# A change to a kernel

A Trainium2 kernel in raw Bass. Each change is traced through the code before it is run; then its result is given, and at the end why.

## The inputs

From the reference program:

~~~python
kernel_name = 'mk_xattn_ffn_d1_seqx_r4_3fc444'
~~~

The reference program's inputs, by name, type and shape:

~~~text
x: float32 [128, 128, 256]
ctx_1024: float32 [128, 128, 256]
L0_xattn_Wq: float32 [256, 256]
L0_xattn_Wk: float32 [256, 256]
L0_xattn_Wv: float32 [256, 256]
L0_xattn_lambda_q1: float32 [8]
L0_xattn_lambda_q2: float32 [8]
L0_xattn_lambda_k1: float32 [8]
L0_xattn_lambda_k2: float32 [8]
L0_ffn_gate_w: float32 [16, 256]
L0_ffn_w_gate: float32 [16, 256, 128]
L0_ffn_w_up: float32 [16, 256, 128]
L0_ffn_w_down: float32 [16, 128, 256]
L0_ffn_ws_gate: float32 [256, 128]
L0_ffn_ws_up: float32 [256, 128]
L0_ffn_ws_down: float32 [128, 256]
~~~

## The kernel

This version passes the check below. Parts that the changes do not touch are left out, as marked.

~~~python
from contextlib import ExitStack
import concourse.bass as bass
from concourse import mybir
ALU = mybir.AluOpType
ACT = mybir.ActivationFunctionType
AX = mybir.AxisListType
F32 = mybir.dt.float32
BF16 = mybir.dt.bfloat16
F32R = mybir.dt.float32r
U32 = mybir.dt.uint32
I32 = mybir.dt.int32
P = 128
# ... lines 13 to 15 left out
ROWS = 48
# ... lines 17 to 19 left out
SLOT = 32
# ... lines 21 to 23 left out
TOPK = 2
COMBINE_AT = (8, 13)
TURN_AT = (7, 12, 15)
class Step:
    def __init__(self, k, off, unroll=2):
        self.k, self.off, self.unroll = k, off, unroll
    def plus(self, n):
        return Step(self.k, self.off + n, self.unroll)
    def idx(self):
        return self.off if self.k is None else self.k * self.unroll + self.off
    def par(self):
        return self.off % 2
    def pair(self):
        return Step(self.k, self.off // 2, self.unroll // 2)
    def is_in(self, lo, hi):
        return self.k is not None or lo <= self.off < hi
def program(nc, x, ctxT, lq1, lk1, lq2, lk2, wqT, wkT, wvT, gate_wT, w_gu, w_dn, ws_gu, ws_dn, out):
    NB, _, D = x.shape
    NS = NB // 2
    T = NB * P
    E = gate_wT.shape[-1]
    NT = T // P + E
    E2 = TOPK * E
    REG = T + 2 * P
    N_FIRST = E // 2 * REG
# ... lines 49 to 52 left out
    SW = 2 * P
    HID = w_dn.shape[0]
    VW = 2 * HEADS * SLOT
    RW = D + 4
# ... lines 57 to 59 left out
    RING = 16
# ... lines 61 to 64 left out
    rows_dram = [nc.dram_tensor(f"rows_dram{k}", (N_FIRST, RW), F32, kind="Internal").ap() for k in range(TOPK)]
    sums_dram = nc.dram_tensor("sums_dram", (N_FIRST, D), F32, kind="Internal").ap()
    base_dram = nc.dram_tensor("base_dram", (N_FIRST, D), F32, kind="Internal").ap()
    out_rows = out.rearrange("b p d -> (b p) d")
    with ExitStack() as st:
        def sb(name, shape, dt=F32):
            return st.enter_context(nc.sbuf_tensor(name, shape, dt))
        def ps(name):
            return st.enter_context(nc.psum_tensor(name, [P, 512], F32))
        def sem(name):
            return st.enter_context(nc.semaphore(name))
# ... lines 76 to 119 left out
        rowt = [sb(f"rowt{i}", [P, 2, RW]) for i in range(2)]
# ... lines 121 to 129 left out
        ident = sb("ident", [P, P])
# ... lines 131 to 140 left out
        ez = sb("ez", [P, 2 * E, 2])
        ez1 = sb("ez1", [P, 2 * E])
        score = sb("score", [P, 2, E])
        top = sb("top", [P, 2, 8])
# ... lines 145 to 183 stand in the diff
        hid_T = [v_sb[0][:, i * P:(i + 1) * P] for i in range(4)]
        d_w, d_x, d_c, d_we = sem("d_w"), sem("d_x"), sem("d_c"), sem("d_we")
        a_wh, v_wl, v_x, a_ch, g_cl = sem("a_wh"), sem("v_wl"), sem("v_x"), sem("a_ch"), sem("g_cl")
        d_res = [sem(f"d_res{i}") for i in range(2)]
        d_qw, d_kw = sem("d_qw"), sem("d_kw")
        d_stk = [[sem(f"d_stk{u}{h}") for h in range(2)] for u in range(2)]
# ... lines 190 to 204 stand in the diff
        p_su, p_sd = sem("p_su"), sem("p_sd")
        a_x, a_v, a_q, a_sh = sem("a_x"), sem("a_v"), sem("a_q"), sem("a_sh")
        a_k, a_n1, a_n2 = sem("a_k"), sem("a_n1"), sem("a_n2")
        a_h, a_e, a_mT, a_exp, a_lam = sem("a_h"), sem("a_e"), sem("a_mT"), sem("a_exp"), sem("a_lam")
        v_q, v_red, v_mx, v_s1, v_s2 = sem("v_q"), sem("v_red"), sem("v_mx"), sem("v_s1"), sem("v_s2")
        v_mxa, v_ps, v_zero, v_sg, v_sh = sem("v_mxa"), sem("v_ps"), sem("v_zero"), sem("v_sg"), sem("v_sh")
        v_bs, v_rl, v_cb, v_b1, v_b2, v_lam = sem("v_bs"), sem("v_rl"), sem("v_cb"), sem("v_b1"), sem("v_b2"), sem("v_lam")
        v_rt, v_hot, v_pf, v_pos, v_next = sem("v_rt"), sem("v_hot"), sem("v_pf"), sem("v_pos"), sem("v_next")
        g_set, a_qb, g_qs, g_kr, a_kb, g_ks = (sem("g_set"), sem("a_qb"), sem("g_qs"), sem("g_kr"), sem("a_kb"),
                                               sem("g_ks"))
        g_mxa, g_mx = sem("g_mxa"), sem("g_mx")
        g_att, g_x2, g_r1, g_r2, g_nb1, g_nb2 = (sem("g_att"), sem("g_x2"), sem("g_r1"), sem("g_r2"), sem("g_nb1"),
# ... lines 217 to 223 stand in the diff
        PW_Q, PW_K = len(Q_RUNS) * 16, len(K_RUNS) * 16
# ... lines 225 to 231 stand in the diff
            if s.k is None:
                v = inc * s.off + j
                if last is not None:
                    v = min(v, inc * last)
                if v > 0:
                    eng.wait_ge(sem, v)
            else:
                eng.wait_ge(sem, s.k * (s.unroll * inc) + (inc * s.off + j))
                if plain or eng.engine in (mybir.EngineType.SP, mybir.EngineType.Pool):
                    eng.sem_inc(passed, 1)
        def wait_par(eng, sems, inc, s, before=0):
# ... lines 243 to 247 left out
            else:
                eng.wait_ge(sems[s.off % ring], s.k * (inc * s.unroll // ring) + v)
                if eng.engine in (mybir.EngineType.SP, mybir.EngineType.Pool):
                    eng.sem_inc(passed, 1)
        def pipeline(eng, body, first, lo, hi, end, unroll):
            for it in range(first, lo):
                body(Step(None, it))
            with eng.Fori(0, (hi - lo) // unroll) as k:
                for off in range(unroll):
                    body(Step(k, lo + off, unroll))
            for it in range(hi, end):
                body(Step(None, it))
        def steps(eng, body):
            pipeline(eng, body, first, lo, hi, end, 2)
        N_ALL = TOPK * NT
# ... lines 263 to 269 stand in the diff
            with eng.Fori(0, (MID[0] - 32) // TURN) as k:
                for off in range(TURN):
                    body(Step(k, 32 + off, TURN))
            for j in range(*MID):
                body(Step(None, j))
            with eng.Fori(0, (LAST - MID[1]) // TURN) as k:
                for off in range(TURN):
                    body(Step(k, MID[1] + off, TURN))
            for j in range(LAST, N_ALL + 2):
                body(Step(None, j))
# ... lines 280 to 289 stand in the diff
        block = st.enter_context(nc.Block())
        @block.sync
        def _(sp):
            sp.dma_start(x_in[:, :, :], x_g[0]).then_inc(d_x, 16)
            sp.dma_start(c_in[:, :, :], ctxT[0]).then_inc(d_c, 16)
            for n, src in enumerate((wqT, wkT, wvT)):
# ... lines 296 to 313 left out
            def put_max(s, u):
                wait(sp, a_mT, 2, s, u + 1)
                for h in range(2):
                    row = 64 * h + ROWS
                    sp.dma_start(q_st[s.par()][row:row + 2, u, :, :],
                                 mxT[u][2 * SHH * h:2 * SHH * (h + 1), :]).then_inc(d_m[u], 16)
            def step(it):
# ... lines 321 to 352 left out
                if b.is_in(0, NS):
                    wait(sp, g_x2, 4, it, 0)
                    sp.dma_start(x_res[1 - p][:, :, :],
                                 x_g[bass.ds(b.idx(), 1)].rearrange("g p u d -> (g p) u d")).then_inc(d_res[1 - p], 16)
                if xs.plus(1).is_in(1, NS):
                    wait(sp, a_n1, 2, xs, 2)
                    sp.dma_start(x_in[:, :, :],
                                 x_g[bass.ds(xs.plus(1).idx(), 1)].rearrange("g p u d -> (g p) u d")).then_inc(d_x, 16)
                if it.k is None and 0 <= it.off < lo:
                    e = slice(it.off * E // lo, (it.off + 1) * E // lo)
# ... lines 363 to 375 stand in the diff
            def first_row(t):
                if (t.k is None, t.off) not in held:
                    held[t.k is None, t.off] = load(sp, row_tab[0:1, bass.ds(t.idx(), 1)], N_FIRST - P)
                return held[t.k is None, t.off]
            def tile(j):
# ... lines 381 to 395 stand in the diff
                    r = first_row(t)
                    sp.dma_start(part[t.off % RING][:, :],
                                 (base_dram, sums_dram)[t.off // NT][bass.ds(r, P), :]).then_inc(d_part[t.off % RING], 16)
            tiles(sp, tile)
            for i in range(RING):
                sp.wait_ge(d_eo[i], 16 * (N_ALL // RING))
        @block.tensor
        def _(pe):
            pe.wait_ge(d_w, 16 * N_W)
            pe.wait_ge(g_set, SETUP)
            pe.wait_ge(v_wl, N_SPLIT)
            M0, M1 = ms_ps
            OT, TO = o_ps
# ... lines 409 to 418 left out
            def both(it, b, k, do_c, do_b):
# ... lines 420 to 426 left out
                for i in range(CHUNK):
                    if do_b:
                        mm = maxima(b, k, i)
                        if i == CHUNK - 1:
                            mm.then_inc(p_mx, 1)
                    if do_c:
                        mm = scores(it, k, i)
# ... lines 434 to 469 left out
            def project(n, src, bank, m):
                for h in range(DK):
                    mm = product(bank[:, m * SW:(m + 1) * SW], [w[:, n, h, m * P:(m + 1) * P] for w in (w_hi, w_lo)],
                                 [c[:, h, :] for c in src], h == 0, h == DK - 1)
                return mm
            def value(s, u):
                for h in range(DK):
                    mm = product(M0[:, u * SW:(u + 1) * SW], [c[s.par()][:, h, u * P:(u + 1) * P] for c in (c_hi, c_lo)],
                                 [w[:, 2, h, :] for w in (w_hi, w_lo)], h == 0, h == DK - 1)
                return mm
            def gate_up(k):
                for h in range(DK):
                    mm = pe.matmul(M1[:, k * SW:(k + 1) * SW], ws_gu_sb[:, h, k * HID:(k + 1) * HID], h2T[:, h, :],
                                   start=(h == 0), stop=(h == DK - 1))
                return mm
            def logits():
                for u in range(2):
                    for h in range(DK):
                        mm = pe.matmul(M0[:, u * E:(u + 1) * E], h2T[:, h, u * P:(u + 1) * P], gw_sb[:, h, :],
                                       start=(h == 0), stop=(h == DK - 1))
                return mm
            def clear(it, bank, n):
                a, b, d, r = it.plus(3), it.plus(1), it.plus(-1), it.plus(-2)
                users = {"M0": (((a_v, 1, b, 1),), ((a_e, 1, r, 1),), ((v_base, 1, r, 1),), ((v_pf, 1, r, 1),),
                                ((a_k, 2, a, 2),)),
                         "M1": (((v_x, 1, a, 1),), ((v_sh, 1, r, 1),), ((v_q, 1, a, 1),), ((a_h, 1, d, 1),)),
                         "TO": (((a_mT, 2, it, 2),), ((v_cb, 4, d, 4),), ((v_cb, 4, it, 1),),
                                ((a_mT, 2, b, 1),), ((v_cb, 4, it, 2),), ((v_cb, 4, it, 3),))}[bank]
                for i, user in enumerate(users):
                    if it.k is None or i == (n - 1) % len(users):
                        for sem, inc, s, j in user:
                            wait(pe, sem, inc, s, j if i < n else j - inc, last=NS)
            def side(it, k):
                a, b, d, r = it.plus(3), it.plus(1), it.plus(-1), it.plus(-2)
                do_a, do_b, do_c, do_d, do_r = (s.is_in(0, NS) for s in (a, b, it, d, r))
# ... lines 505 to 508 left out
                if k in (1, 2) and do_b:
                    if k == 1:
                        clear(it, "M0", 0)
                    mm = value(b, k - 1)
                    if k == 2:
                        mm.then_inc(p_v, 1)
# ... lines 515 to 530 stand in the diff
                if k in TURN_AT and do_c:
                    h = TURN_AT.index(k)
                    clear(it, "TO", (2, 4, 5)[h])
                    turn_out(it, h)
                if k in (8, 9) and do_r:
# ... lines 536 to 539 left out
                    mm = pe.matmul(M0[:, u * D:(u + 1) * D], sh_h[:, u * P:(u + 1) * P], ws_dn_sb[:, :], start=True, stop=True)
                    if k == 9:
                        mm.then_inc(p_sd, 1)
                if k in (9, 10) and do_a:
# ... lines 544 to 546 left out
                    mm = project(0, (x_hi, x_lo), M1, k - 9)
# ... lines 548 to 558 left out
                if k in (13, 14) and do_a:
# ... lines 560 to 562 left out
                    mm = project(1, (c_hi[a.par()], c_lo[a.par()]), M0, k - 13)
                    if k == 14:
                        mm.then_inc(p_k, 1)
                if k == 13 and do_d:
                    clear(it, "M1", 3)
                    wait(pe, a_n2, 2, d, 2)
                    for u in range(2):
                        for h in range(DK):
                            mm = pe.transpose(M1[:, h * SW + u * P:h * SW + (u + 1) * P],
                                              rowt[d.par()][:, u, h * P:(h + 1) * P], ident[:, :])
                    mm.then_inc(p_hT, 1)
            def step(it):
                b, d = it.plus(1), it.plus(-1)
                for k in range(NCH):
                    cur, prev = it.is_in(0, NS), k < 2 and d.is_in(0, NS)
                    if cur or prev or k >= 2:
                        if it.is_in(0, NS + (1 if k < 2 else 0)):
                            wait(pe, a_exp, NCH, it, k - 1)
                    both(it, b, k, cur, b.is_in(0, NS))
                    if k == 1 and prev:
                        attend(d, NCH - 2)
                    elif k % 2 and k > 1 and cur:
# ... lines 585 to 610 stand in the diff
            pe.wait_ge(a_o, 4 * NS)
            pe.wait_ge(v_row, 2)
            pe.wait_ge(d_we, 16 * 2 * lo)
# ... lines 614 to 618 left out
            def tile(j):
                t = j.plus(2)
                up = expert_of(t) if t.is_in(0, N_ALL) else None
                t = j.plus(-2)
                down = expert_of(t) if t.is_in(0, N_ALL) else None
                t = j.plus(4)
                if t.is_in(0, N_ALL):
                    wait_par(pe, d_row, 16, t)
                    wait(pe, a_tp, 1, t, -1)
                    for h in range(DK):
                        mm = pe.transpose(tp_ps[t.off % 2][:, h * P:(h + 1) * P], tok[t.off % RING][:, h * P:(h + 1) * P],
                                          ident[:, :])
                    mm.then_inc(p_tp, 1)
                t = j.plus(2)
                if t.is_in(0, N_ALL):
                    wait(pe, a_tp, 1, t, 1)
                    wait(pe, v_hid, 1, t, -1)
                    for h in range(DK):
                        mm = pe.matmul(gu_ps[t.off % 2][:, 0:2 * HID], rows_T[t.off % 4][:, h * P:(h + 1) * P],
                                       w_gu_sb[:, bass.ds(up, 1), h, :].rearrange("p e n -> p (e n)"), start=(h == 0),
                                       stop=(h == DK - 1))
                    mm.then_inc(p_gu, 1)
                t = j
                if t.is_in(0, N_ALL):
                    wait(pe, v_hid, 1, t, 1)
                    wait(pe, a_hT, 1, t, -1)
                    pe.transpose(hp_ps[t.off % 2][:, 0:P], hid[t.off % 4][:, :], ident[:, :]).then_inc(p_hp, 1)
                t = j.plus(-2)
                if t.is_in(0, N_ALL):
                    wait(pe, a_hT, 1, t, 1)
                    wait(pe, v_res, 1, t, -1)
                    pe.matmul(eo_ps[t.off % 2][:, 0:D], hid_T[t.off % 4][:, :],
                              w_dn_sb[:, bass.ds(down, 1), :].rearrange("p e n -> p (e n)"), start=True,
                              stop=True).then_inc(p_eo, 1)
            tiles(pe, tile)
        @block.scalar
        def _(act):
            M0, M1 = ms_ps
            TO = o_ps[1]
# ... lines 658 to 677 left out
                nc.scalar.activation(*halves[0], ACT.Copy)
                nc.scalar.activation(*halves[1], ACT.Identity, scale=lam_col[:, 0:1]).then_inc(a_o, 1)
# ... lines 680 to 685 stand in the diff
                        wait(act, p_pv, NCH, it, k - 3)
                        nc.scalar.activation(prob[k % 4][:, :], st_ps[k % 2][:, :], ACT.Exp,
                                             scale=float(HALF) ** -0.5).then_inc(a_exp, 1)
                    if k == 0 and do_a:
                        wait(act, p_xT, 1, a, 1)
                        wait(act, p_q, 1, a)
                        nc.scalar.activation(rnd(x_hi[:, :, :]), M1[:, :], ACT.Copy).then_inc(a_x, 1)
# ... lines 693 to 739 left out
                    if k == 14 and do_d:
                        wait(act, p_hT, 1, d, 1)
                        wait(act, p_lg, 1, d)
                        wait(act, p_su, 1, d)
                        nc.scalar.activation(h2T[:, :, :], M1[:, :], ACT.Copy).then_inc(a_h, 1)
                    if k == 15 and do_a:
                        wait(act, p_k, 1, a, 1)
                        wait(act, d_kw, PW_K, a)
                        wait(act, g_kr, 1, a)
# ... lines 749 to 756 stand in the diff
                    wait(act, p_tp, 1, t, 1)
                    wait(act, p_gu, 1, t, -3)
                    nc.scalar.activation(rows_T[t.off % 4][:, :], tp_ps[t.off % 2][:, 0:D], ACT.Copy).then_inc(a_tp, 1)
                t = j.plus(2)
                if t.is_in(0, N_ALL):
                    wait(act, p_gu, 1, t, 1)
                    wait(act, v_hid, 1, t, -3)
                    nc.scalar.activation(gate[t.off % 4][:, :], gu_ps[t.off % 2][:, 0:HID], ACT.Silu).then_inc(a_gate, 1)
                t = j
                if t.is_in(0, N_ALL):
# ... lines 767 to 780 stand in the diff
            M0, M1 = ms_ps
            TO = o_ps[1]
# ... lines 783 to 787 left out
            v.tensor_tensor(lam_p[:, :, :], lam_in[:, 0:2, :], lam_in[:, 2:4, :], ALU.mult).then_inc(v_lam, 1)
            dve.wait_ge(v_lam, 1)
            v.tensor_reduce(lam_s[:, :], lam_p[:, :, :], AX.X, ALU.add).then_inc(v_lam, 1)
# ... lines 791 to 873 left out
            def choice(s):
                wait(dve, v_rt, RT, s, 6)
                v.tensor_tensor(hot[:, :, :, :], iota_e[:, :].unsqueeze(1).unsqueeze(1).to_broadcast([P, 2, TOPK, E]),
                                topi[:, :, 0:TOPK].unsqueeze(3).to_broadcast([P, 2, TOPK, E]),
# ... lines 878 to 898 stand in the diff
                v.scalar_tensor_tensor(row[:, :, C_W:C_W + TOPK], top[:, :, 0:TOPK], ROUTE_SCALE,
                                       part.unsqueeze(2).to_broadcast([P, 2, TOPK]), ALU.mult,
                                       ALU.mult).then_inc(v_pf, 1)
            def positions(s):
                wait(dve, v_ps, 3, s, 3)
                wait_par(dve, d_scat, SCAT, s.plus(-2))
                wait_par(dve, d_base, BASES, s.plus(-2))
# ... lines 906 to 910 left out
            def step(it):
                a, b, d, xs, r = it.plus(3), it.plus(1), it.plus(-1), it.plus(4), it.plus(-2)
                do_a, do_b, do_c, do_d, do_xs, do_r = (s.is_in(0, NS) for s in (a, b, it, d, xs, r))
# ... lines 914 to 946 left out
            n_tab = [0]
            def tab(ins):
                ins.then_inc(v_tab, 1)
# ... lines 950 to 992 stand in the diff
                    wait(dve, a_gate, 1, t, 1)
                    wait(dve, p_hp, 1, t, -3)
                    v.tensor_tensor(hid[t.off % 4][:, :], gate[t.off % 4][:, :], gu_ps[t.off % 2][:, HID:2 * HID],
                                    ALU.mult).then_inc(v_hid, 1)
                t = j.plus(-2)
                if t.is_in(0, N_ALL):
                    wait(dve, p_eo, 1, t, 1)
                    wait_par(dve, d_part, 16, t)
                    sums, weight = part[t.off % RING], tok[t.off % RING][:, C_W + t.off // NT:C_W + t.off // NT + 1]
                    v.scalar_tensor_tensor(sums, eo_ps[t.off % 2][:, 0:D], weight, sums, ALU.mult,
                                           ALU.add).then_inc(v_res, 1)
            tiles(dve, tile)
        @block.gpsimd
        def _(gp):
            g = nc.gpsimd
# ... lines 1008 to 1015 stand in the diff
            for m, fill in ((ident, 1.0), (identb, 1.0)):
                g.affine_select(out=m[:, :], in_=m[:, :], compare_op=ALU.not_equal, fill=fill, base=0,
# ... lines 1018 to 1054 stand in the diff
                wait(gp, g_ve, 1, s, 1)
                g.tensor_tensor(mv[:, :, 1], ve_n[:, :], neghalf[:, :], ALU.pow).then_inc(g_r, 1)
                wait(gp, g_r, 1, s, 1)
                for u in range(2):
                    g.tensor_scalar(nb[:, u:u + 1], mv[:, u, 0:1], mv[:, u, 1:2], -1.0, ALU.mult,
                                    ALU.mult).then_inc(g_nb, 1)
            def first_maxima(s):
                wait(gp, v_red, NCH, s, NCH // 2)
                wait(gp, p_mT, 2, s, -1)
                g.tensor_copy(mxp[:, 0, :, 0, :], mx[:, 0, :].rearrange("p (h j) -> p h j", h=2)).then_inc(g_mxa, 1)
                wait(gp, g_mxa, 1, s, 1)
# ... lines 1066 to 1076 left out
            def residual(s, h):
# ... lines 1078 to 1081 left out
                two = o_sc[h % 2][:, :, :].rearrange("p (g two h) d -> p g two (h d)", g=2, two=2)
# ... lines 1083 to 1085 left out
                if h == 0:
                    wait_par(gp, d_res, 16, s)
                    wait(gp, v_base, 1, s.plus(-1))
                    wait(gp, a_n2, 2, s.plus(-1))
                g.tensor_tensor(x2[p][:, u, m * P:(m + 1) * P].rearrange("p (h d) -> p h d", d=DH), att[:, :, :],
                                x_res[p][:, u, m * P:(m + 1) * P].rearrange("p (h d) -> p h d", d=DH),
                                ALU.add).then_inc(g_x2, 1)
            def numbers(s):
                if s.k is not None or s.off >= 2:
                    wait_par(gp, d_scat, SCAT, s.plus(-2))
                    ids = rowt[s.par()].bitcast(U32)[:, :, C_TOK]
# ... lines 1097 to 1104 stand in the diff
                                     base_t[p][:, u, :], None).then_inc(d_base[p], 16)
            def step(it):
                a, b, k2, d, xs, r = it.plus(3), it.plus(1), it.plus(2), it.plus(-1), it.plus(4), it.plus(-2)
                do_a, do_b, do_k, do_c, do_d, do_xs, do_r = (s.is_in(0, NS) for s in (a, b, k2, it, d, xs, r))
# ... lines 1109 to 1117 left out
                    residual(d, 3)
                if do_a:
# ... lines 1120 to 1131 stand in the diff
                if do_c:
                    residual(it, 0)
                if do_a:
                    split(a, q_rest, qp, a_qb, g_qs)
                if do_r:
                    wait(gp, v_pos, 1, r, 1)
                    wait(gp, v_next, 1, r, 1)
# ... lines 1139 to 1155 stand in the diff
                    sums, row = part[t.off % RING], tok[t.off % RING].bitcast(U32)
                    wait(gp, v_res, 1, t, 1)
                    if t.off < NT:
                        g.indirect_dma_start(sums_dram[:, :], bass.IndirectOffsetOnAxis(
                            ap=row[:, C_NEXT:C_NEXT + 1], axis=0), sums, None,
                            bounds_check=N_FIRST - 1, oob_is_err=False).then_inc(d_eo[t.off % RING], 16)
                    else:
                        g.indirect_dma_start(out_rows, bass.IndirectOffsetOnAxis(
                            ap=row[:, C_TOK:C_TOK + 1], axis=0), sums, None,
                            bounds_check=T - 1, oob_is_err=False).then_inc(d_eo[t.off % RING], 16)
# ... lines 1166 to 1203 left out
~~~

## The check

Each version is built for the chip and then run in the instruction-level simulator with its race detector on. The run must end, and the outputs must be finite and agree with the reference within bounds. A version can fail by a data race, a semaphore race, a deadlock, NaN or inf, wrong values, a read of memory that it has not written, or a refusal by the build. The simulator fills memory that was never written with NaN and refuses most reads of bytes that still belong to an earlier tile.

## Change 1, to the kernel above

~~~diff
--- before.py
+++ after.py
@@ -145,39 +145,23 @@
         topi = sb("topi", [P, 2, 8], U32)
         hot = sb("hot", [P, 2, TOPK, E], BF16)
         no_row = sb("no_row", [P, RW])
-        base = sb("base", [P, 2, E2])
-        pb = sb("pb", [P, 2, E2])
+        base = sb("base", [P, 2, TOPK, E + 1])
         hotp = sb("hotp", [P, 2, TOPK, E])
         posi = [sb(f"posi{i}", [P, 2, TOPK], U32) for i in range(2)]
-        first_pos = sb("first_pos", [P, E2])
-        sign = sb("sign", [P, E2])
-        count = sb("count", [P, E2])
-        upto = sb("upto", [E2, E2])
-        tiles_i = sb("tiles_i", [P, E2], I32)
-        tiles_s = sb("tiles_s", [P, E2], I32)
-        tiles_f = sb("tiles_f", [P, E2])
-        turn_r = sb("turn_r", [P, E2])
-        far_r = sb("far_r", [P, E2])
-        stood = sb("stood", [E2, 3])
-        tiles_n, turns, far = stood[:, 0:1], stood[:, 1:2], stood[:, 2:3]
-        last_t = sb("last_t", [E2, 1])
-        twice = sb("twice", [E2, 1])
-        of_k = sb("of_k", [E2, TOPK])
-        jump = sb("jump", [E2, 1])
-        turn_k = sb("turn_k", [E2, TOPK])
-        jump_k = sb("jump_k", [E2, TOPK])
-        iota_t = sb("iota_t", [E2, NT])
-        tile_row = sb("tile_row", [1, NT])
-        past = sb("past", [E2, NT])
+        first_q = sb("first_q", [P, TOPK, E])
+        tiles_i = sb("tiles_i", [P, TOPK, E], I32)
+        tiles_s = sb("tiles_s", [P, TOPK, E], I32)
+        ends = [sb(f"ends{i}", [P, TOPK, E // 2 + E]) for i in range(2)]
+        starts = sb("starts", [P, TOPK, E])
+        tile_no = sb("tile_no", [P, 2])
+        tile_q = sb("tile_q", [P, 2])
+        past = sb("past", [P, 2, TOPK, E + 1])
+        vals = sb("vals", [P, TOPK, 3, E + 1])
+        of_tile = sb("of_tile", [P, 2, TOPK * 3, E + 1])
+        found = sb("found", [P, 2, TOPK, 3])
+        tile_r = sb("tile_r", [P, 2, TOPK])
         expert_tab = sb("expert_tab", [1, TOPK * NT], I32)
-        row_f = sb("row_f", [1, TOPK * NT])
-        row_g = sb("row_g", [1, TOPK * NT])
-        over = sb("over", [1, TOPK * NT])
-        row_d = sb("row_d", [1, TOPK * NT])
         row_tab = sb("row_tab", [1, TOPK * NT], I32)
-        pad_e = sb("pad_e", [1, E2])
-        pad_f = sb("pad_f", [1, E2])
-        pad_tab = sb("pad_tab", [1, E2], I32)
         rows_T = [prob[i // 2][:, i % 2 * DK * P:(i % 2 + 1) * DK * P] for i in range(4)]
         gate = [prob[2][:, i * HID:(i + 1) * HID] for i in range(4)]
         hid = [prob[3][:, i * HID:(i + 1) * HID] for i in range(4)]
@@ -190,15 +174,14 @@
         d_m = [sem(f"d_m{i}") for i in range(2)]
         d_scat = [sem(f"d_scat{i}") for i in range(2)]
         d_base = [sem(f"d_base{i}") for i in range(2)]
-        d_padb = sem("d_padb")
-        d_pad = [sem(f"d_pad{k}") for k in range(TOPK)]
+        d_late, d_pad = sem("d_late"), sem("d_pad")
         d_row = [sem(f"d_row{i}") for i in range(RING)]
         d_part = [sem(f"d_part{i}") for i in range(RING)]
         d_eo = [sem(f"d_eo{i}") for i in range(RING)]
-        v_tab, p_tab, v_row, v_pad = sem("v_tab"), sem("p_tab"), sem("v_row"), sem("v_pad")
+        v_tab, p_tab, v_row = sem("v_tab"), sem("p_tab"), sem("v_row")
         p_tp, a_tp, p_gu, a_gate, v_hid = sem("p_tp"), sem("a_tp"), sem("p_gu"), sem("a_gate"), sem("v_hid")
         p_hp, a_hT, p_eo, v_res = sem("p_hp"), sem("a_hT"), sem("p_eo"), sem("v_res")
-        g_ones, g_tok = sem("g_ones"), sem("g_tok")
+        g_ones, g_tok, g_tab = sem("g_ones"), sem("g_tok"), sem("g_tab")
         p_xT, p_v, p_q, p_k = sem("p_xT"), sem("p_v"), sem("p_q"), sem("p_k")
         p_hT, p_lg, p_pf, p_mT = sem("p_hT"), sem("p_lg"), sem("p_pf"), sem("p_mT")
         p_st, p_pv, p_mx, p_o, a_o = sem("p_st"), sem("p_pv"), sem("p_mx"), sem("p_o"), sem("a_o")
@@ -217,7 +200,7 @@
                                                  sem("g_nb2"))
         v_base, g_ve1, g_ve2 = sem("v_base"), sem("g_ve1"), sem("g_ve2")
         passed = sem("passed")
-        SETUP = 29
+        SETUP = 18
         N_W = 10
         N_SPLIT = 3
         Q_RUNS, K_RUNS = ((0, 0, 3), (3, 0, 2), (5, 0, 1)), ((0, 0, 2), (2, 0, 2), (4, 0, 1), (5, 2, 1))
@@ -225,7 +208,7 @@
         STK = 2 * 16
         MR = 2 * 16
         SCAT, BASES = 4 * 16, 2 * 16
-        TAB_COUNT, TAB_TILES, TAB_PAST = 3, 7, 15
+        TABS, IN_TAB = 16, 15
         RT = 9
         first, lo, hi, end = -4, 4, NS - 6, NS + 3
         def wait(eng, sem, inc, s, j=0, last=None, plain=False):
@@ -263,7 +246,7 @@
         MID = NT - 16, NT + 16
         TURN = 48
         LAST = MID[1] + (N_ALL - 10 - MID[1]) // TURN * TURN
-        assert (MID[0] - 32) // TURN * (TURN // 6) == E and (MID[0] - 32) % TURN == 0
+        assert (MID[0] - 32) % TURN == 0
         def tiles(eng, body):
             for j in range(-10, 32):
                 body(Step(None, j))
@@ -280,10 +263,8 @@
         def load(eng, entry, most):
             return nc.values_load(entry, engines=(eng.engine,), min_val=0, max_val=most,
                                   skip_runtime_bounds_check_because="VectorE clamps the tables' entries")
-        def pad_rows(eng, lo, hi):
-            for e in range(lo, hi):
-                r = load(eng, pad_tab[0:1, e:e + 1], N_FIRST - P)
-                eng.dma_start(rows_dram[0][bass.ds(r, P), :], no_row[:, :]).then_inc(d_pad[0], 16)
+        def pads(rows, g0):
+            return rows.rearrange("(g r) w -> r g w", r=REG)[g0:g0 + P]
         def rnd(ap):
             return ap.bitcast(F32R)
         split_w = [(w_in[:, n, :, :], w_hi[:, n, :, :], w_lo[:, n, :, :]) for n in range(3)]
@@ -363,13 +344,11 @@
                     sp.dma_start(w_gu_sb[:, e], w_gu[:, e]).then_inc(d_we, 16)
                     sp.dma_start(w_dn_sb[:, e, :], w_dn[:, e]).then_inc(d_we, 16)
             steps(sp, step)
-            sp.wait_ge(v_pad, 1)
-            pad_rows(sp, 0, E // 2)
-            sp.wait_ge(d_pad[0], 16 * E)
+            sp.wait_ge(d_pad, 16 * 8)
             for i in range(2):
-                sp.wait_ge(d_scat[i], SCAT * (NS // 2))
+                sp.wait_ge(d_scat[i], SCAT * (NS // 2) - 2 * 16 * i)
                 sp.wait_ge(d_base[i], BASES * (NS // 2))
-            sp.wait_ge(v_row, 2)
+            sp.wait_ge(v_row, 1)
             sp.wait_ge(p_st, NCH * NS)
             sp.wait_ge(p_mx, NCH * NS)
             held = {}
@@ -381,15 +360,13 @@
                 t = j.plus(10)
                 if t.is_in(0, N_ALL):
                     if t.k is None and t.off == NT:
-                        sp.wait_ge(d_pad[1], 16 * 2 * E)
+                        sp.wait_ge(d_late, 16 * 2)
                     wait_par(sp, d_eo, 16, t.plus(-RING))
                     r = first_row(t)
                     sp.dma_start(tok[t.off % RING][:, :],
                                  rows_dram[t.off // NT][bass.ds(r, P), :]).then_inc(d_row[t.off % RING], 16)
                 t = j.plus(4)
                 if t.is_in(0, N_ALL):
-                    if t.k is None and t.off == 0:
-                        sp.wait_ge(d_padb, 16 * E)
                     if t.k is None and t.off == NT:
                         for i in range(RING):
                             sp.wait_ge(d_eo[i], 16 * (NT // RING))
@@ -515,16 +492,16 @@
                 if k == 2 and do_c:
                     clear(it, "TO", 0)
                     turn_max(it, 1)
+                if k == 3 and do_r:
+                    clear(it, "M0", 1)
+                    wait(pe, a_h, 1, r, 1)
+                    logits().then_inc(p_lg, 1)
                 if k in (3, 5) and do_r:
                     if k == 3:
                         clear(it, "M1", 1)
-                        wait(pe, a_h, 1, r, 1)
                     mm = gate_up(k // 2 - 1)
                     if k == 5:
                         mm.then_inc(p_su, 1)
-                if k == 3 and do_r:
-                    clear(it, "M0", 1)
-                    logits().then_inc(p_lg, 1)
                 if k == 4 and do_d:
                     clear(it, "TO", 1)
                     turn_out(d, 3)
@@ -585,26 +562,19 @@
                         attend(it, k - 3)
                     side(it, k)
             steps(pe, step)
-            pe.wait_ge(v_tab, TAB_TILES)
+            pe.wait_ge(v_tab, TABS)
             pe.wait_ge(a_h, NS)
             pe.wait_ge(v_sh, NS)
             pe.wait_ge(a_v, NS)
             pe.wait_ge(a_e, NS)
             pe.wait_ge(v_base, NS)
             pe.wait_ge(a_k, 2 * NS)
-            pe.wait_ge(v_cb, 4 * NS)
-            for n, row in enumerate((tiles_f, turn_r, far_r)):
-                mm = pe.transpose(M0[0:E2, n * P:(n + 1) * P], row[:, :], ident[:, :])
-            mm.then_inc(p_tab, 1)
-            pe.wait_ge(v_tab, TAB_TILES + 1)
-            pe.matmul(M1[0:E2, 0:1], upto[:, :], tiles_n, start=True, stop=True).then_inc(p_tab, 1)
-            pe.wait_ge(v_tab, TAB_PAST)
-            for k in range(TOPK):
-                half = slice(k * NT, (k + 1) * NT)
-                pe.matmul(M0[0:1, half], of_k[:, k:k + 1], past[:, :], start=True, stop=True)
-                pe.matmul(M1[0:1, half], turn_k[:, k:k + 1], past[:, :], start=True, stop=True)
-                mm = pe.matmul(TO[0:1, half], jump_k[:, k:k + 1], past[:, :], start=True, stop=True)
-            mm.then_inc(p_tab, 1)
+            for bank, table in ((M1, tile_r[:, :, :]), (M0, found[:, :, :, 0])):
+                for k in range(TOPK):
+                    pe.transpose(bank[0:1, k * NT:k * NT + P], table[:, 0, k:k + 1], ident[:, :])
+                    mm = pe.transpose(bank[0:1, k * NT + P:(k + 1) * NT], table[0:NT - P, 1, k:k + 1],
+                                      ident[0:NT - P, 0:NT - P])
+                mm.then_inc(p_tab, 1)
             pe.wait_ge(a_exp, NCH * NS)
             pe.wait_ge(v_red, NCH * NS)
             pe.wait_ge(v_cb, 4 * NS)
@@ -680,6 +650,12 @@
             def step(it):
                 a, b, k2, d, xs, r = it.plus(3), it.plus(1), it.plus(2), it.plus(-1), it.plus(4), it.plus(-2)
                 do_a, do_b, do_k, do_c, do_d, do_xs, do_r = (s.is_in(0, NS) for s in (a, b, k2, it, d, xs, r))
+                if it.k is None and -3 <= it.off < 1:
+                    dram, w = ((rows_dram[0], RW), (base_dram, D), (rows_dram[1], RW), (sums_dram, D))[it.off + 3]
+                    act.wait_ge(g_set, SETUP)
+                    for i in range(2):
+                        act.dma_start(pads(dram, (0, REG - P)[i % 2]),
+                                      no_row[:, 0:w].unsqueeze(1).to_broadcast([P, E // 2, w])).then_inc(d_pad, 16)
                 for k in range(NCH):
                     if do_c:
                         wait(act, p_st, NCH, it, k + 1)
@@ -749,8 +725,6 @@
                         nc.scalar.activation(kp[:, 0, :], M0[:, :], ACT.Copy).then_inc(a_k, 1)
                         nc.scalar.activation(k_all[:, :], M0[:, :], ACT.Copy).then_inc(a_k, 1)
             steps(act, step)
-            act.wait_ge(v_pad, 1)
-            pad_rows(act, E // 2, E)
             def tile(j):
                 t = j.plus(4)
                 if t.is_in(0, N_ALL):
@@ -767,14 +741,7 @@
                     wait(act, p_hp, 1, t, 1)
                     wait(act, p_eo, 1, t, -3)
                     nc.scalar.activation(hid_T[t.off % 4][:, :], hp_ps[t.off % 2][:, 0:P], ACT.Copy).then_inc(a_hT, 1)
-            def tile_and_pad(j):
-                tile(j)
-                if j.k is not None and j.off < MID[0] and j.off % 3 == 2:
-                    dram, row = ((rows_dram[1], no_row[:, :]), (sums_dram, no_row[:, 0:D]))[j.off % 6 // 3]
-                    e = Step(j.k, E + (j.off - 32) // 6, TURN // 6)
-                    r = load(act, pad_tab[0:1, bass.ds(e.idx(), 1)], N_FIRST - P)
-                    act.dma_start(dram[bass.ds(r, P), :], row).then_inc(d_pad[1], 16)
-            tiles(act, tile_and_pad)
+            tiles(act, tile)
         @block.vector
         def _(dve):
             v = nc.vector
@@ -878,21 +845,22 @@
                                 ALU.is_equal).then_inc(v_hot, 1)
             def places(s):
                 row = rowt[s.par()]
-                tot = M0[:, 2 * E2:4 * E2].rearrange("p (u e) -> p u e", u=2)
+                tot = M0[:, 2 * E2:4 * E2].rearrange("p (u k e) -> p u k e", u=2, k=TOPK)
+                came = base[:, :, :, 1:]
                 place = M0[:, 0:2 * E2]
                 both, safe, part = (M0[:, 4 * E2 + 2 * i:4 * E2 + 2 * i + 2] for i in range(3))
                 wait(dve, p_pf, 1, s, 1)
                 v.tensor_reduce(both, top[:, :, 0:TOPK], AX.X, ALU.add).then_inc(v_rt, 1)
-                v.tensor_tensor(base[:, 1, :], base[:, 0, :], tot[:, 0, :], ALU.add).then_inc(v_ps, 1)
+                v.tensor_tensor(came[:, 1], came[:, 0], tot[:, 0], ALU.add).then_inc(v_ps, 1)
                 wait(dve, v_rt, RT, s, 7)
                 v.tensor_scalar(safe, both, 1e-20, None, ALU.add).then_inc(v_rt, 1)
                 wait(dve, v_ps, 3, s, 1)
-                v.tensor_tensor(place.rearrange("p (u e) -> p u e", u=2), place.rearrange("p (u e) -> p u e", u=2),
-                                base[:, :, :], ALU.add).then_inc(v_ps, 1)
+                placed = place.rearrange("p (u k e) -> p u k e", u=2, k=TOPK)
+                v.tensor_tensor(placed, placed, came, ALU.add).then_inc(v_ps, 1)
                 wait(dve, v_rt, RT, s, 8)
                 v.reciprocal(part, safe).then_inc(v_rt, 1)
                 wait(dve, v_ps, 3, s, 2)
-                v.tensor_tensor(base[:, 0, :], base[:, 1, :], tot[:, 1, :], ALU.add).then_inc(v_bs, 1)
+                v.tensor_tensor(came[:, 0], came[:, 1], tot[:, 1], ALU.add).then_inc(v_bs, 1)
                 v.tensor_tensor(hotp[:, :, :, :].rearrange("p u k e -> p (u k e)"),
                                 hot[:, :, :, :].rearrange("p u k e -> p (u k e)"), place, ALU.mult).then_inc(v_ps, 1)
                 wait(dve, v_rt, RT, s, 9)
@@ -950,43 +918,39 @@
                 n_tab[0] += 1
                 dve.wait_ge(v_tab, n_tab[0])
             dve.wait_ge(v_bs, NS)
-            dve.wait_ge(g_set, SETUP)
-            tab(v.tensor_tensor(base[:, 1, :], base[:, 0, :], sign[:, :], ALU.mult))
-            tab(v.tensor_tensor(count[:, :], base[:, 1, :], first_pos[:, :], ALU.subtract))
-            tab(v.tensor_tensor(count[:, :], count[:, :], sign[:, :], ALU.mult))
-            assert n_tab[0] == TAB_COUNT
-            tab(v.tensor_scalar(tiles_f[:, :], count[:, :], float(P - 1), None, ALU.add))
-            tab(v.tensor_copy(tiles_i[:, :], tiles_f[:, :]))
-            tab(v.tensor_scalar(tiles_s[:, :], tiles_i[:, :], 7, None, ALU.logical_shift_right))
-            tab(v.tensor_copy(tiles_f[:, :], tiles_s[:, :]))
-            assert n_tab[0] == TAB_TILES
+            dve.wait_ge(g_tab, IN_TAB)
+            came = base[:, 0, :, 1:]
+            half = E // 2
+            def upto(i):
+                return ends[i][:, :, half:]
+            tab(v.tensor_tensor(tiles_i[:, :, :], came, first_q[:, :, :], ALU.subtract))
+            tab(v.tensor_scalar(tiles_s[:, :, :], tiles_i[:, :, :], 7, None, ALU.logical_shift_right))
+            tab(v.tensor_copy(upto(0), tiles_s[:, :, :]))
+            tab(v.scalar_tensor_tensor(starts[:, :, :], upto(0), -float(P), came, ALU.mult, ALU.add))
+            v.tensor_tensor(vals[:, :, 2, 0:E], starts[:, :, :], base[:, 0, :, 0:E], ALU.subtract).then_inc(v_tab, 1)
+            n_tab[0] += 1
+            for i in range(4):
+                tab(v.tensor_tensor(upto(1 - i % 2), upto(i % 2), ends[i % 2][:, :, half - (1 << i):half + E - (1 << i)], ALU.add))
+            for c in range(2):
+                v.tensor_scalar(past[:, c, :, :], ends[0][:, :, half - 1:], tile_no[:, c:c + 1], None,
+                                ALU.is_le).then_inc(v_tab, 1)
+            n_tab[0] += 2
+            for c in range(2):
+                dve.wait_ge(v_tab, n_tab[0] - 1 + c)
+                v.tensor_tensor(of_tile[:, c].rearrange("p (k j) e -> p k j e", k=TOPK),
+                                past[:, c, :, :].unsqueeze(2).to_broadcast([P, TOPK, 3, E + 1]), vals[:, :, :, :],
+                                ALU.mult).then_inc(v_tab, 1)
+            n_tab[0] += 2
+            dve.wait_ge(v_tab, n_tab[0])
+            tab(v.tensor_reduce(found[:, :, :, :].rearrange("p c k j -> p c (k j)"), of_tile[:, :, :, :], AX.X, ALU.add))
+            for c in range(2):
+                v.scalar_tensor_tensor(tile_r[:, c], found[:, c, :, 2], tile_q[:, c:c + 1], found[:, c, :, 1], ALU.add,
+                                       ALU.mult).then_inc(v_tab, 1)
+            assert n_tab[0] + 2 == TABS, n_tab
             dve.wait_ge(p_tab, 1)
-            tab(v.tensor_copy(stood[:, :], M0[0:E2, 0:3 * P].rearrange("e (n p) -> e n p", n=3)[:, :, 0]))
-            tab(v.tensor_scalar(pad_e[:, :], sign[0:1, :], -1.0, -float(P - 1) / 2, ALU.add, ALU.mult))
-            tab(v.tensor_tensor(pad_f[:, :], base[0:1, 1, :], pad_e[:, :], ALU.subtract))
-            v.tensor_copy(pad_tab[:, :], pad_f[:, :]).then_inc(v_pad, 1)
+            v.tensor_scalar(row_tab[:, :], M1[0:1, 0:N_ALL], -(P - 1) / 2, 0.0, ALU.add, ALU.max).then_inc(v_row, 1)
             dve.wait_ge(p_tab, 2)
-            tab(v.tensor_copy(last_t[:, :], M1[0:E2, 0:1]))
-            assert n_tab[0] == TAB_PAST - 4
-            tab(v.scalar_tensor_tensor(twice[:, :], last_t[:, :], 2.0, tiles_n, ALU.mult, ALU.subtract))
-            tab(v.tensor_scalar(jump[:, :], twice[:, :], turns, -float(P) / 2, ALU.mult, ALU.mult))
-            v.tensor_scalar(past[:, :], iota_t[:, :], last_t[:, 0:1], None, ALU.is_ge)
-            v.tensor_scalar(turn_k[:, :], of_k[:, :], turns, None, ALU.mult)
-            tab(v.tensor_tensor(jump[:, :], jump[:, :], far, ALU.add))
-            tab(v.tensor_scalar(jump_k[:, :], of_k[:, :], jump[:, 0:1], None, ALU.mult))
-            assert n_tab[0] == TAB_PAST
-            dve.wait_ge(p_tab, 3)
-            v.tensor_scalar(expert_tab[:, :], M0[0:1, 0:TOPK * NT], float(E - 1), None, ALU.min).then_inc(v_row, 1)
-            tab(v.tensor_scalar(over[:, :], M0[0:1, 0:TOPK * NT], float(E), None, ALU.is_ge))
-            tab(v.scalar_tensor_tensor(row_g[:, :].rearrange("p (k t) -> p k t", k=TOPK),
-                                       M1[0:1, 0:N_ALL].rearrange("p (k t) -> p k t", k=TOPK), 1.0,
-                                       tile_row[:, :].unsqueeze(1).to_broadcast([1, TOPK, NT]), ALU.add, ALU.mult))
-            tab(v.tensor_tensor(row_f[:, :], row_g[:, :], TO[0:1, 0:N_ALL], ALU.add))
-            for k in range(TOPK):
-                half = slice(k * NT, (k + 1) * NT)
-                tab(v.scalar_tensor_tensor(row_d[:, half], row_f[:, half], pad_f[:, k * E:k * E + 1], over[:, half],
-                                           ALU.subtract, ALU.mult))
-            v.tensor_tensor(row_tab[:, :], row_f[:, :], row_d[:, :], ALU.subtract).then_inc(v_row, 1)
+            v.tensor_scalar(expert_tab[:, :], M0[0:1, 0:N_ALL], float(E - 1), None, ALU.min).then_inc(v_row, 1)
             def tile(j):
                 t = j.plus(2)
                 if t.is_in(0, N_ALL):
@@ -1008,8 +972,7 @@
             n = 0
             for ins in ([g.memset(ident[:, :], 0.0), g.memset(identb[:, :], 0.0), g.memset(upper[:, :], 1.0),
                          g.memset(onesb[:, :], 1.0), g.memset(neghalf[:, :], -0.5), g.memset(no_row[:, :], 0.0),
-                         g.memset(upto[:, :], 1.0), g.memset(of_k[:, 0:1], 0.0), g.memset(of_k[:, 1:2], 1.0),
-                         g.memset(ez[:, :, 1], 1.0)]):
+                         g.memset(ez[:, :, 1], 1.0), g.memset(base[:, 0, :, 0:1], 0.0)]):
                 ins.then_inc(g_set, 1)
                 n += 1
             gp.wait_ge(g_set, n)
@@ -1018,37 +981,40 @@
                                 pattern=[[-1, P]], channel_multiplier=1)
             g.affine_select(out=upper[:, :], in_=upper[:, :], compare_op=ALU.is_gt, fill=0.0, base=0,
                             pattern=[[1, P]], channel_multiplier=-1).then_inc(g_set, 1)
-            g.affine_select(out=upto[:, :], in_=upto[:, :], compare_op=ALU.is_ge, fill=0.0, base=0,
-                            pattern=[[1, E2]], channel_multiplier=-1).then_inc(g_set, 1)
-            g.memset(of_k[0:E, 0:1], 1.0).then_inc(g_set, 1)
-            g.memset(of_k[0:E, 1:2], 0.0).then_inc(g_set, 1)
-            gp.wait_ge(g_set, n + 4)
-            g.memset(upto[0:E, E:E2], 0.0).then_inc(g_set, 1)
             g.iota(iota_e[:, :], pattern=[[1, E]], base=0, channel_multiplier=0,
-                   allow_small_or_imprecise_dtypes=True).then_inc(g_set, 1)
-            for m in (base[:, 0, :], first_pos):
-                for k in range(TOPK):
-                    g.iota(m[:, k * E:(k + 1) * E].rearrange("p (g b) -> p g b", b=2),
-                           pattern=[[REG, E // 2], [REG - 1, 2]], base=0, channel_multiplier=0,
-                           allow_small_or_imprecise_dtypes=True).then_inc(g_set, 1)
-            for m, one, two in ((sign, 1, -1), (turn_r, -2, 2), (far_r, T + P, P)):
-                g.iota(m[:, :].rearrange("p (g b) -> p g b", b=2), pattern=[[0, E], [two - one, 2]], base=one,
-                       channel_multiplier=0, allow_small_or_imprecise_dtypes=True).then_inc(g_set, 1)
-            g.iota(iota_t[:, :], pattern=[[1, NT]], base=0, channel_multiplier=0,
-                   allow_small_or_imprecise_dtypes=True).then_inc(g_set, 1)
-            g.iota(tile_row[:, :], pattern=[[P, NT]], base=0, channel_multiplier=0,
                    allow_small_or_imprecise_dtypes=True).then_inc(g_set, 1)
             for i in range(2):
                 g.iota(rowt[i].bitcast(U32)[:, :, C_TOK], pattern=[[P, 2]], base=i * SW, channel_multiplier=1).then_inc(g_set, 1)
             for at, number in ((C_TOK, T), (C_NEXT, NOWHERE)):
                 g.iota(no_row.bitcast(U32)[:, at:at + 1], pattern=[[0, 1]], base=number,
                        channel_multiplier=0).then_inc(g_set, 1)
-            assert n + 4 + 14 == SETUP - 1
-            gp.wait_ge(g_set, SETUP - 1)
-            g.tensor_tensor(base[:, 0, :], base[:, 0, :], sign[:, :], ALU.mult).then_inc(g_set, 1)
+            def of_spaces(m, at, count, by, first, done):
+                g.iota(m.rearrange("p (g b) -> p g b", b=2)[:, 0:count, at], pattern=[[by, count]], base=first,
+                       channel_multiplier=0, allow_small_or_imprecise_dtypes=True).then_inc(done, 1)
+            FIRST_UP, FIRST_DOWN = P, -(REG - 1 - P)
+            for k in range(TOPK):
+                of_spaces(base[:, 0, k, 1:], 0, E // 2, REG, FIRST_UP, g_set)
+                of_spaces(base[:, 0, k, 1:], 1, E // 2, -REG, FIRST_DOWN, g_set)
+            assert n + 10 == SETUP
+            gp.wait_ge(g_set, SETUP)
             for i in range(2):
                 g.memset(k_st[i][:, :, :, :], -1.0).then_inc(g_ones, 1)
-            gp.wait_ge(g_set, SETUP)
+            m = 0
+            for ins in (g.memset(ends[0][:, :, :], 0.0), g.memset(ends[1][:, :, :], 0.0), g.memset(vals[:, :, 0:2, :], 1.0), g.memset(vals[:, :, 2, E:], 0.0)):
+                ins.then_inc(g_tab, 1)
+                m += 1
+            gp.wait_ge(g_tab, m)
+            g.memset(vals[:, :, 0, 0:1], 0.0).then_inc(g_tab, 1)
+            for k in range(TOPK):
+                of_spaces(first_q[:, k, :], 0, E // 2, REG, FIRST_UP - (P - 1), g_tab)
+                of_spaces(first_q[:, k, :], 1, E // 2, -REG, FIRST_DOWN - (P - 1), g_tab)
+                of_spaces(vals[:, k, 1, 1:], 0, E // 2, 0, -2, g_tab)
+                of_spaces(vals[:, k, 1, 1:], 1, E // 2 - 1, 0, 2, g_tab)
+            g.iota(tile_no[:, :], pattern=[[P, 2]], base=0, channel_multiplier=1,
+                   allow_small_or_imprecise_dtypes=True).then_inc(g_tab, 1)
+            gp.wait_ge(g_tab, m + 10)
+            g.tensor_scalar(tile_q[:, :], tile_no[:, :], float(P), (P - 1) / 2, ALU.mult, ALU.add).then_inc(g_tab, 1)
+            assert m + 11 == IN_TAB
             def norm_terms(s, mv, nb, ve_n, v_s, g_ve, g_r, g_nb):
                 wait(gp, v_s, 2, s, 2)
                 g.tensor_scalar(ve_n[:, :], mv[:, :, 1], EPS, None, ALU.add).then_inc(g_ve, 1)
@@ -1097,8 +1063,9 @@
                     g.tensor_scalar(ids, ids, 2 * SW, None, ALU.add).then_inc(g_tok, 1)
             def scatter(s, u, k):
                 p = s.par()
+                last = s.k is None and s.off == NS - 1 and k
                 g.indirect_dma_start(rows_dram[k][:, :], bass.IndirectOffsetOnAxis(ap=posi[p][:, u, k:k + 1], axis=0),
-                                     rowt[p][:, u, :], None).then_inc(d_scat[p], 16)
+                                     rowt[p][:, u, :], None).then_inc(d_late if last else d_scat[p], 16)
             def scatter_base(s, u):
                 p = s.par()
                 g.indirect_dma_start(base_dram[:, :], bass.IndirectOffsetOnAxis(ap=posi[p][:, u, 0:1], axis=0),
@@ -1120,12 +1087,14 @@
                     context_low(a)
                 if do_b:
                     first_maxima(b)
-                if it.plus(-3).is_in(0, NS):
+                last = it.k is None and it.off == NS + 1
+                do_base = it.plus(-3).is_in(0, NS - 1)
+                if do_base:
                     wait(gp, v_base, 1, it.plus(-3), 1)
                     scatter_base(it.plus(-3), 0)
                 if do_d:
                     norm_terms(d, mv2, nb2, ve2, v_s2, g_ve2, g_r2, g_nb2)
-                if it.plus(-3).is_in(0, NS):
+                if do_base:
                     scatter_base(it.plus(-3), 1)
                 if do_r:
                     numbers(r)
@@ -1139,17 +1108,19 @@
                     wait(gp, v_pf, 1, r, 1)
                     wait(gp, g_tok, 1, r, -1)
                     scatter(r, 0, 0)
+                    if last:
+                        scatter(r, 1, 0)
+                        wait(gp, v_base, 1, r, 1)
+                        scatter_base(r, 0)
+                        scatter_base(r, 1)
                     scatter(r, 0, 1)
                 if do_c:
                     residual(it, 1)
                 if do_r:
-                    scatter(r, 1, 0)
+                    if not last:
+                        scatter(r, 1, 0)
                     scatter(r, 1, 1)
             steps(gp, step)
-            gp.wait_ge(v_pad, 1)
-            for e in range(E):
-                r = load(gp, pad_tab[0:1, e:e + 1], N_FIRST - P)
-                g.dma_start(base_dram[bass.ds(r, P), :], no_row[:, 0:D]).then_inc(d_padb, 16)
             def tile(j):
                 t = j.plus(-2)
                 if t.is_in(0, N_ALL):
~~~

### Trace

1. The hunks, in order.
   - SBUF: `base` becomes `[P,2,TOPK,E+1]`. `pb` and the old table tiles go; `first_q, ends, starts, tile_no, tile_q, past, vals, of_tile, found, tile_r` come.
   - Semaphores: `d_padb`, `v_pad` and the two-entry `d_pad` go; `d_late`, one `d_pad` and `g_tab` come. `SETUP` is 18, `TABS` 16, `IN_TAB` 15. An assert is loosened, and `pads` replaces `pad_rows`.
   - SP: new waits on `d_pad`, `d_scat`, `v_row` and `d_late`.
   - PE: `logits` precedes `gate_up` at k=3; the table matmuls become eight transposes into M1 and M0.
   - ACT: pad DMAs move to steps -3..0, and `tile_and_pad` goes.
   - DVE: `places` uses `came`; the table chain is rewritten.
   - Pool: setup, then `scatter`, `do_base` and the order in the last step.

2. Setup counts. The list holds 8 memsets (ident, identb, upper, onesb, neghalf, no_row, ez, base), so n=8. The ident affine_selects carry no increment. After them: upper 1, iota_e 1, rowt 2, no_row 2, `of_spaces` 4, together 10. 8+10=18=`SETUP`. The old text gives 15 increments where its assert says 14, so its waits were one short; the new count is exact. For `g_tab`: 4 memsets, then 1+8+1=10, then `tile_q`, together 15=`IN_TAB`. The memsets under the iotas are closed by `gp.wait_ge(g_tab, m)`.

3. `v_tab` counts. tiles_i 1, tiles_s 2, upto(0) 3, starts 4, vals 5, four sums 9, two `past` 11. `of_tile` waits for 10 and 11 and brings 13, `found` 14, two `tile_r` 16. `assert n_tab[0] + 2 == TABS` is 14+2. The unwaited `vals` write is read only after the wait for 10. PE waits for 16.

4. Sizes. The prefix sum has shifts 1, 2, 4, 8. `half-(1<<i)` at i=3 is 0 when E=16, half=8; the old assert gives (NT-48)/6=E, so NT=144 and T=16384. `ends` has 8 zero columns before 16 sums, and four rounds finish in `ends[0]`. `past` reads `ends[0][:, :, half-1:]`, 17 columns, the first a memset zero. All reads are covered.

5. Is the row arithmetic right? An even list starts at P and grows up; an odd one is held negated from -(REG-1-P). `came - first_q` is count+127, and >>7 gives the tile count n. `vals[2]` telescopes: the sum through expert e is came_e - 128·N_e, and `tile_q` adds 128t+63.5. The sign row is 1, -2, +2, ..., so it is +1 for even and -1 for odd. Up: q+63.5-63.5=q. Down: -q-127. The last up tile (t=N_e-1) begins at came-128, so the ragged part is at the front. With count 1 an up tile starts at P+1-128=2; a down tile starts at REG-129 and ends at REG-2. Each falls inside a pad plus real rows.

6. Tiles past the end: `vals[1][E]` stays 1, so the sign becomes -1+1=0, `tile_r` is 0, and max(-63.5,0) gives row 0, which is all pad. Expert 16 is clamped to 15. Every number is below 2^19 with halves, exact in fp32. The largest start stays under N_FIRST-P, since a down list holds at least one token when it has a tile.

7. Pads. `pads` yields [P, 8, w] at offsets 0 and REG-P of every region. Counts of one k sum to at most T, and P..REG-1-P has exactly T rows, so scatters never touch pads. Four steps of two DMAs give 8×16, which SP awaits in full. `act.wait_ge(g_set, SETUP)` precedes the read of `no_row`, which is never rewritten. A partial `d_pad` count is never used. `sums_dram` pads, previously written during the first round, are now written before any tile.

8. Last pair. NS is even since `hi-lo` steps by 2; NS-1 is parity 1. Two k=1 scatters go to `d_late`, so `d_scat[1]` totals 64·(NS/2)-32, the awaited value. `d_late` reaches 32 and is awaited at t.off==NT, j=NT-10, in the static range NT-16..NT+15. Round one reads `rows_dram[0]` only, so the deferral is harmless there. Does `tok` or `part` alias `rowt`, which that DMA reads? Their definitions are left out; nothing printed shows it.

9. Does the new `wait(gp, v_base, 1, r, 1)` at it=NS+1 hang? `positions` for NS-1 needs base scatters of NS-3, issued at gp step NS. No residual runs at NS+1 (d=NS). The printed lines show no cycle. `do_base` covers pairs 0..NS-2 and the last step covers NS-1, so `d_base` still totals BASES·NS/2.

10. PE. At k=3 `wait(pe, a_h, 1, r, 1)` stands before `logits` and therefore before `gate_up`; the set of waits before `p_su` is unchanged. For the tables, M1 is written first, `p_tab` 1 frees DVE to read M1 while PE writes M0: different banks, so no collision. PE waits on the ACT and `v_base` readers; DVE's own earlier readers precede `v_tab` 16. The transposes [128,1] and [16,1] with matching ident slices fill columns 0..143 and 144..287. The gap to later M0/M1 use is closed by `pe.wait_ge(v_row, 2)`.

11. Removed waits. `v_row` now increments row_tab first, so SP's wait for 1 covers its only table; PE's wait for 2 covers `expert_tab`. DVE's lost `g_set` wait is covered by `g_tab`, raised after Pool's wait for SETUP. ACT and Pool lose `v_pad`, but their tile bodies start on `p_tp` and `v_res`, both later. The old `d_pad[0]` wait implied ACT had ended its steps; `v_row` still implies `a_h`, `a_e`, `a_k` through PE.

12. Legality. TT patterns have three free dims, as `hot` does; scalars are fp32 columns; no VectorE op takes two PSUM tensors (`placed` reads PSUM plus SBUF). Pool touches SBUF only. SBUF shrinks: four `row_*` tiles alone free 4608 bytes.

13. Nothing found fails. The riskiest new access is the late `rows_dram[1]` scatter, closed by `sp.wait_ge(d_late, 16 * 2)`; what remains is unseen aliasing or a leftover name. The forecast is a pass.

Verdict before the run: it passes the check (chance of passing: 77 in 100).

### Result

The version passed the check. It also gave the right result on a Trainium2 chip.

## Why change 1 passed

A near version failed with a data race:

~~~text
RaceCondition: Single-core race (core 0)
WRITE(sums_dram) without proper synchronization with prior op WRITE(sums_dram) that updates d_eo6 to 16, but this WRITE only waited on d_eo6 >= 0. Both are SDMA packets (numbered per (queue, engine) ring, over the whole run, in the order their producers registered them): prior is packet #390 on SWDGE queue 0 (qPoolDynamic) engine 12; current is packet #391 on SWDGE queue 0 (qPoolDynamic) engine 0: different SDMA engines of one queue, and nothing but a waited semaphore orders packets across engines. Remedy: wait the earlier DMA's semaphore before issuing the later one, or keep every packet of o [cut]
[cut]
~~~

From that version to this one (the hunks that bear on the fault; 5 others are left out):

~~~diff
--- before.py
+++ after.py
@@ -920,23 +920,24 @@
             dve.wait_ge(v_bs, NS)
             dve.wait_ge(g_tab, IN_TAB)
-            came = base[:, 0, :, :]
+            came = base[:, 0, :, 1:]
             half = E // 2
-            tab(v.tensor_tensor(tiles_i[:, :, :], came[:, :, 0:E], first_q[:, :, :], ALU.subtract))
+            def upto(i):
+                return ends[i][:, :, half:]
+            tab(v.tensor_tensor(tiles_i[:, :, :], came, first_q[:, :, :], ALU.subtract))
             tab(v.tensor_scalar(tiles_s[:, :, :], tiles_i[:, :, :], 7, None, ALU.logical_shift_right))
-            tab(v.tensor_copy(ends[0][:, :, half:half + E], tiles_s[:, :, :]))
-            v.tensor_tensor(vals[:, :, 3, 0:E], came[:, :, 1:E + 1], came[:, :, 0:E], ALU.subtract).then_inc(v_tab, 1)
-            v.tensor_tensor(vals[:, :, 3, E:E + 1], came[:, :, 0:1], came[:, :, E:E + 1], ALU.subtract).then_inc(v_tab, 1)
+            tab(v.tensor_copy(upto(0), tiles_s[:, :, :]))
+            tab(v.scalar_tensor_tensor(starts[:, :, :], upto(0), -float(P), came, ALU.mult, ALU.add))
+            v.tensor_tensor(vals[:, :, 2, 0:E], starts[:, :, :], base[:, 0, :, 0:E], ALU.subtract).then_inc(v_tab, 1)
+            n_tab[0] += 1
+            for i in range(4):
+                tab(v.tensor_tensor(upto(1 - i % 2), upto(i % 2), ends[i % 2][:, :, half - (1 << i):half + E - (1 << i)], ALU.add))
+            for c in range(2):
+                v.tensor_scalar(past[:, c, :, :], ends[0][:, :, half - 1:], tile_no[:, c:c + 1], None,
+                                ALU.is_le).then_inc(v_tab, 1)
             n_tab[0] += 2
-            tab(v.scalar_tensor_tensor(vals[:, :, 2, 0:E], ends[0][:, :, half:half + E], -float(P), vals[:, :, 2, 0:E],
-                                       ALU.mult, ALU.add))
-            for i in range(4):
-                now, then = ends[1 - i % 2], ends[i % 2]
-                tab(v.tensor_tensor(now[:, :, half:half + E], then[:, :, half:half + E],
-                                    then[:, :, half - (1 << i):half + E - (1 << i)], ALU.add))
             for c in range(2):
-                tab(v.tensor_scalar(past[:, c, :, :], ends[0][:, :, half:half + E + 1], tile_no[:, c:c + 1], None, ALU.is_le))
-            for c in range(2):
+                dve.wait_ge(v_tab, n_tab[0] - 1 + c)
                 v.tensor_tensor(of_tile[:, c].rearrange("p (k j) e -> p k j e", k=TOPK),
-                                past[:, c, :, :].unsqueeze(2).to_broadcast([P, TOPK, 4, E + 1]), vals[:, :, :, :],
+                                past[:, c, :, :].unsqueeze(2).to_broadcast([P, TOPK, 3, E + 1]), vals[:, :, :, :],
                                 ALU.mult).then_inc(v_tab, 1)
             n_tab[0] += 2
@@ -944,13 +945,9 @@
             tab(v.tensor_reduce(found[:, :, :, :].rearrange("p c k j -> p c (k j)"), of_tile[:, :, :, :], AX.X, ALU.add))
             for c in range(2):
-                v.scalar_tensor_tensor(place_q[:, c], found[:, c, :, 2], tile_q[:, c:c + 1], found[:, c, :, 3], ALU.add,
-                                       ALU.min).then_inc(v_tab, 1)
-            n_tab[0] += 2
-            dve.wait_ge(v_tab, n_tab[0])
-            v.scalar_tensor_tensor(place_r[:, :, :], place_q[:, :, :], (P - 1) / 2, found[:, :, :, 1], ALU.add,
-                                   ALU.mult).then_inc(v_tab, 1)
-            assert n_tab[0] + 1 == TABS, n_tab
+                v.scalar_tensor_tensor(tile_r[:, c], found[:, c, :, 2], tile_q[:, c:c + 1], found[:, c, :, 1], ALU.add,
+                                       ALU.mult).then_inc(v_tab, 1)
+            assert n_tab[0] + 2 == TABS, n_tab
             dve.wait_ge(p_tab, 1)
-            v.tensor_scalar(row_tab[:, :], M1[0:1, 0:N_ALL], -(P - 1) / 2, None, ALU.add).then_inc(v_row, 1)
+            v.tensor_scalar(row_tab[:, :], M1[0:1, 0:N_ALL], -(P - 1) / 2, 0.0, ALU.add, ALU.max).then_inc(v_row, 1)
             dve.wait_ge(p_tab, 2)
             v.tensor_scalar(expert_tab[:, :], M0[0:1, 0:N_ALL], float(E - 1), None, ALU.min).then_inc(v_row, 1)
@@ -976,5 +973,5 @@
             for ins in ([g.memset(ident[:, :], 0.0), g.memset(identb[:, :], 0.0), g.memset(upper[:, :], 1.0),
                          g.memset(onesb[:, :], 1.0), g.memset(neghalf[:, :], -0.5), g.memset(no_row[:, :], 0.0),
-                         g.memset(ez[:, :, 1], 1.0), g.memset(base[:, 0, :, E:], float(P))]):
+                         g.memset(ez[:, :, 1], 1.0), g.memset(base[:, 0, :, 0:1], 0.0)]):
                 ins.then_inc(g_set, 1)
                 n += 1
@@ -1004,21 +1001,19 @@
                 g.memset(k_st[i][:, :, :, :], -1.0).then_inc(g_ones, 1)
             m = 0
-            for ins in (g.memset(ends[0][:, :, :], 0.0), g.memset(ends[1][:, :, :], 0.0), g.memset(vals[:, :, 0:2, :], 1.0)):
+            for ins in (g.memset(ends[0][:, :, :], 0.0), g.memset(ends[1][:, :, :], 0.0), g.memset(vals[:, :, 0:2, :], 1.0), g.memset(vals[:, :, 2, E:], 0.0)):
                 ins.then_inc(g_tab, 1)
                 m += 1
             gp.wait_ge(g_tab, m)
-            g.memset(ends[0][:, :, E // 2 + E:], -1.0).then_inc(g_tab, 1)
-            g.memset(vals[:, :, 0, E:], 0.0).then_inc(g_tab, 1)
-            g.memset(vals[:, :, 2, E:], float(FIRST_UP)).then_inc(g_tab, 1)
-            g.tensor_tensor(vals[:, :, 2, 0:E], base[:, 0, :, 1:], base[:, 0, :, 0:E], ALU.subtract).then_inc(g_tab, 1)
+            g.memset(vals[:, :, 0, 0:1], 0.0).then_inc(g_tab, 1)
             for k in range(TOPK):
                 of_spaces(first_q[:, k, :], 0, E // 2, REG, FIRST_UP - (P - 1), g_tab)
                 of_spaces(first_q[:, k, :], 1, E // 2, -REG, FIRST_DOWN - (P - 1), g_tab)
-                of_spaces(vals[:, k, 1, 0:E], 0, E // 2, 0, -2, g_tab)
-                of_spaces(vals[:, k, 1, 0:E], 1, E // 2, 0, 2, g_tab)
-            for m2, by in ((tile_no, 1), (tile_q, P)):
-                g.iota(m2[:, :], pattern=[[P * by, 2]], base=0, channel_multiplier=by,
-                       allow_small_or_imprecise_dtypes=True).then_inc(g_tab, 1)
-            assert m + 14 == IN_TAB
+                of_spaces(vals[:, k, 1, 1:], 0, E // 2, 0, -2, g_tab)
+                of_spaces(vals[:, k, 1, 1:], 1, E // 2 - 1, 0, 2, g_tab)
+            g.iota(tile_no[:, :], pattern=[[P, 2]], base=0, channel_multiplier=1,
+                   allow_small_or_imprecise_dtypes=True).then_inc(g_tab, 1)
+            gp.wait_ge(g_tab, m + 10)
+            g.tensor_scalar(tile_q[:, :], tile_no[:, :], float(P), (P - 1) / 2, ALU.mult, ALU.add).then_inc(g_tab, 1)
+            assert m + 11 == IN_TAB
             def norm_terms(s, mv, nb, ve_n, v_s, g_ve, g_r, g_nb):
                 wait(gp, v_s, 2, s, 2)
~~~

The place most easily broken is the start row of an expert's tiles. In the near version it was `ALU.min` of two numbers: `found[:, c, :, 2]` plus `tile_q`, which is first + 128·j, and `found[:, c, :, 3]`. The latter telescopes to came - 128, because `base[:, 0, :, E:]` held P. A list whose count is above 128 and not a multiple of 128 thus had its last tile pulled back over rows of the tile before. With 200 rows, the tiles cover 0..127 and 72..199. Rows 72..127 carry one `C_NEXT` each, so two scatters write the same rows of `sums_dram`.

The message shows such a pair: the prior write updates `d_eo6` to 16, the current one waited only for `d_eo6 >= 0`. Likely they are tiles 6 and 7, scattered one after the other.

Now `starts` is `upto(0), -float(P), came, ALU.mult, ALU.add`, that is came - 128·n, and tiles step by 128 from there. They are disjoint, and the surplus rows lie before the first token, in pads whose `C_NEXT` is `NOWHERE`; `bounds_check` with `oob_is_err=False` is there to drop those, though the value of `NOWHERE` is not printed. The rule, from the message: with no drain between them, only a waited semaphore orders packets on different SDMA engines. The Trainium skill's DMA page agrees.

The trace in hindsight. The forecast was right. Step 5 decided it: tiles end at came and "the ragged part is at the front". It did not say that the tiles are therefore disjoint, which is what the near version broke, and step 13 put the risk on `d_late` instead.

False: step 5, "P+1-128=2"; with P = 128 it is 1, still a pad row. False: step 12, "four row_* tiles"; three go (`row_f`, `row_g`, `row_d`), `over` is the fourth part of the 4608 bytes, and `row_tab` stays.

Steps 4, 6, 7, 10 and 12 rest on E = 16, a value fitted by `range(4)`. Step 8's doubt about `rowt` sharing bytes with `tok` or `part` caused no failure in this run; the left-out lines still hide the layout.

To carry over. When a change computes tile start rows, check with a count that is not a multiple of the tile that no real row falls in two tiles, since tiles that scatter by a row's own index then write one destination twice with nothing ordering the writes.
